# A change to a kernel

A Trainium2 kernel in raw Bass. Each change is traced through the code before it is run; then its result is given, and at the end why.

## The inputs

From the reference program:

~~~python
kernel_name = 'mk_lm_tower_d2_tok_ids256_r4_93718d'
~~~

The reference program's inputs, by name, type and shape:

~~~text
x: int32 [32, 512]
L0_tok_freq_bands: float32 [32]
L0_tok_w1: float32 [64, 128]
L0_tok_b1: float32 [128]
L0_tok_gamma: float32 [128]
L0_tok_beta: float32 [128]
L0_tok_w2: float32 [128, 64]
L0_tok_b2: float32 [64]
L0_attn_w_qkv: float32 [64, 192]
L0_attn_b_qkv: float32 [192]
L0_attn_w_proj: float32 [64, 64]
L0_attn_b_proj: float32 [64]
L0_ffn_router_w: float32 [8, 64]
L0_ffn_w1: float32 [8, 64, 64]
L0_ffn_b1: float32 [8, 64]
L0_ffn_w2: float32 [8, 64, 64]
L0_ffn_b2: float32 [8, 64]
L1_attn_Wqkv: float32 [64, 192]
L1_attn_bqkv: float32 [192]
L1_ffn_Wr: float32 [64, 8]
L1_ffn_br: float32 [8]
L1_ffn_W1: float32 [8, 64, 64]
L1_ffn_b1: float32 [8, 64]
L1_ffn_g1: float32 [8, 64]
L1_ffn_be1: float32 [8, 64]
L1_ffn_m1: float32 [8, 64]
L1_ffn_v1: float32 [8, 64]
L1_ffn_W2: float32 [8, 64, 64]
L1_ffn_b2: float32 [8, 64]
L1_ffn_g2: float32 [8, 64]
L1_ffn_be2: float32 [8, 64]
L1_ffn_m2: float32 [8, 64]
L1_ffn_v2: float32 [8, 64]
L1_ffn_Wo: float32 [8, 64, 64]
L1_ffn_bo: float32 [8, 64]
~~~

## The kernel

This version passes the check below. Parts that the changes do not touch are left out, as marked.

~~~python
from contextlib import ExitStack
import math
import numpy as np
import concourse.bass as bass
from concourse import mybir
F32 = mybir.dt.float32
F32R = mybir.dt.float32r
BF16 = mybir.dt.bfloat16
I32 = mybir.dt.int32
ALU = mybir.AluOpType
ACT = mybir.ActivationFunctionType
AX = mybir.AxisListType.X
NB, T, D = 32, 512, 64
NP = NB // 2
NQ = NB // 4
LAST = NP // 4 - 1
HID = 2 * D
NF = D // 2
NE = 8
EP = NE // 2
NH, DH = 8, 8
HL = NH // 2
ROUTES = 32
W_OUT, W_TURNED = 18, 17
KW, DIL = 31, 2
TG = T // DIL
QT = 32
NT = TG // QT
WIN = 64
LN_EPS = 1e-5
BN_EPS = 1e-3
NEG = -1.0e30
MIRROR_NORM = math.sqrt(2.0 / ((D ** -0.5 - 1.0) ** 2 + (D - 1.0) / D))
MIRROR_FIRST, MIRROR = (D ** -0.5 - 1.0) * MIRROR_NORM, D ** -0.5 * MIRROR_NORM
# ... lines 35 to 41 stand in the diff
_at = 0
for _name, _n in CONST_PARTS:
    CONST_AT[_name] = (_at, _n)
    _at += _n
CONST_COLS = _at
SECOND_CONST, THIRD_CONST = CONST_AT["cos"][0], CONST_AT["house"][0]
def constants():
    c = {}
    c["ident"] = np.eye(128)
    w = np.full(D, MIRROR)
    w[0] = MIRROR_FIRST
    c["house"] = np.kron(np.eye(2), np.eye(D) - np.outer(w, w))
# ... lines 54 to 63 stand in the diff
    c["mean128"] = np.full((128, 128), 1.0 / HID)
    t = np.arange(T)[:, None] * np.arange(NF)[None, :] % T * (2 * np.pi / T)
    dft = np.concatenate([np.cos(t), -np.sin(t)], 1)
    c["dft"] = dft.reshape(4, 128, 2 * NF).transpose(1, 0, 2).reshape(128, -1)
    step = np.float32(2.0 * np.pi / T)
    shift = (step * np.arange(T, dtype=np.float32)[None, :]) * np.arange(NF, dtype=np.float32)[:, None]
    shift = shift.astype(np.float64)
    c["cos"], c["sin"] = np.tile(np.cos(shift), (4, 1)), np.tile(np.sin(shift), (4, 1))
    c["group"] = np.kron(np.eye(4), np.ones((NF, 1)))
    c["own"] = np.tile(np.eye(NB), (4, 1))
# ... lines 74 to 98 left out
    return np.ascontiguousarray(np.concatenate([c[n] for n, _ in CONST_PARTS], 1).astype(np.float32))
class Buffers:
    pass
def allocate(nc, ctx):
    s = Buffers()
    def sb(name, shape, dt=F32):
        return ctx.enter_context(nc.sbuf_tensor(name, shape, dt))
    s.const = sb("const", [128, CONST_COLS])
# ... lines 107 to 118 left out
    s.a0_wqk = s.w_in[:, 0:256].rearrange("p (c n) -> p c n", c=2)
# ... lines 120 to 132 left out
    at = 0
# ... lines 134 to 142 left out
    s.rstd = sb("n_rstd", [128, NP // 4, T])
    s.n_sq, s.n_var, s.n_ln, s.n_rstd, s.n_z, s.n_zero, *s.n_hop = [ctx.enter_context(nc.semaphore("n_s_" + x)) for x in (
# ... lines 145 to 147 left out
    s.n_bc = [ctx.enter_context(nc.semaphore(f"n_s_bc{k}")) for k in range(4)]
# ... lines 149 to 162 left out
def const(s, name, rows=128):
    at, n = CONST_AT[name]
    return s.const[0:rows, at:at + n]
def col(s, name, k=0):
    return s.cols[:, COLS[name] + k:COLS[name] + k + 1]
def cols_of(s, name):
    return s.cols[:, COLS[name]:COLS[name] + WIDTH[name]]
# ... lines 170 to 175 stand in the diff
    for e2 in range(2):
        n = 64 * e2
        hf = slice(n, n + 64)
        for name, src in [("a0_bq", a["L0_attn_b_qkv"][0:D]), ("a0_bk", a["L0_attn_b_qkv"][D:2 * D]),
                          ("a0_bv", a["L0_attn_b_qkv"][2 * D:3 * D]), ("a0_bp", a["L0_attn_b_proj"]), ("a1_bq", a["L1_attn_bqkv"][0:D]),
# ... lines 181 to 209 left out
def prepare(nc, s, a):
    with ExitStack() as ctx:
        def sb(name, shape, dt=F32):
            return ctx.enter_context(nc.sbuf_tensor(name, shape, dt))
        def sem(name):
            return ctx.enter_context(nc.semaphore(name))
# ... lines 216 to 228 left out
        bias = sb("bias", [HID, NB])
# ... lines 230 to 232 left out
        ps = [ctx.enter_context(nc.psum_tensor(f"prep_ps{n}", [128, 512], F32)) for n in range(8)]
        p_signal, p_spec, p_phase, p_mag, p_w1, p_gram, p_bias_t, p_bias = ps
        zeroed, x_loaded, const_loaded, w1_loaded = sem("zeroed"), sem("x_loaded"), sem("const_loaded"), sem("w1_loaded")
        other_loaded = sem("other_loaded")
        dve, act, pe = sem("prep_dve"), sem("prep_act"), sem("prep_pe")
        block = ctx.enter_context(nc.Block())
# ... lines 239 to 243 left out
        others = [(col(s, "gamma"), column(a["L0_tok_gamma"])), (col(s, "beta"), column(a["L0_tok_beta"])), (s.tok_w2[:], a["L0_tok_w2"])]
# ... lines 245 to 272 left out
        def _(te):
            ident, ident32 = const(s, "ident"), const(s, "ident", NB)[:, 0:NB]
# ... lines 275 to 279 left out
            dft = const(s, "dft").rearrange("p (c n) -> p c n", c=4)
# ... lines 281 to 297 left out
        def _(ve):
# ... lines 299 to 304 left out
            group = const(s, "group").unsqueeze(1)
# ... lines 306 to 341 left out
            step(v.tensor_tensor(s.gram[:], p_gram[:, 0:128], const(s, "block"), ALU.mult))
# ... lines 343 to 381 left out
def nth(stage, pair):
    return NP * stage + pair + 1
def quad(stage, n):
    return NP // 4 * stage + n + 1
def square(nc, s, p):
    return nc.gpsimd.tensor_tensor(s.sq[p % 8][:], row(s.h, p), row(s.h, p), ALU.mult)
def variance(nc, s, n, bank, start=True, stop=True):
    at = CONST_AT["others"][0] + 6 - 2 * n
    for j in range(4):
        mm = nc.tensor.matmul(bank[32 * j:32 * j + 32, :], s.const[:, at:at + 32], s.sq[4 * (n % 2) + j][:], start=start, stop=stop, skip_group_check=True)
    return mm
def hop(sp, s, stage, tile):
    sp.dma_start(s.spread[stage, tile], s.rstd[:, tile, :]).then_inc(s.n_hop[tile], 16)
def hop_done(stage, tile):
    return 16 * (stage + 1 if tile == 0 else stage)
def spread(sp, s, stage, p, tile):
    for b in range(2):
# ... lines 399 to 405 stand in the diff
def done(n):
    return n + (1 + CREDITS)
def give_credits(eng, *semaphores):
    for sem in semaphores:
        eng.sem_inc(sem, CREDITS)
def row(t, n):
    return t[:, bass.ds(n, 1), :].rearrange("p a b -> p (a b)")
# ... lines 413 to 422 left out
        for lead, stage in stages:
# ... lines 424 to 432 left out
        for lead, stage in stages:
            if k + lead < last * unroll:
                stage(Step(turns, k + lead, unroll))
def unrolled(count, unroll, *stages):
    most = max(lead for lead, _ in stages)
    for n in range(-most, count):
        for lead, stage in stages:
            if 0 <= n + lead < count:
                stage(Step((n + lead) // unroll, (n + lead) % unroll, unroll))
# ... lines 442 to 444 left out
def turn_rows(nc, w, reflect, tmp, total, signal, waited, parts=range(4)):
# ... lines 446 to 453 left out
    if 2 in parts:
        v.wait_ge(signal, waited + 2)
        v.tensor_tensor(tmp, total.unsqueeze(2).broadcast_to([128, n, D]), wide, ALU.mult).then_inc(signal, 1)
# ... lines 457 to 459 left out
def token_features(nc, s, a, windows):
    with ExitStack() as ctx:
        def sb(name, shape, n=2, dt=F32):
            return [ctx.enter_context(nc.sbuf_tensor(f"tf_{name}{k}", shape, dt)) for k in range(n)]
        def ps(name, shape, n):
            return [ctx.enter_context(nc.psum_tensor(f"tf_{name}{k}", shape, F32)) for k in range(n)]
        def sem(name):
            return ctx.enter_context(nc.semaphore("tf_" + name))
        loads = later_loads(s, a)
        feat = [s.z[:, NP + q, :] for q in range(NQ)]
# ... lines 470 to 472 left out
        rstd = s.z[:, 14, :]
        tmp = s.z[:, NP + NQ:NP + NQ + 3, :].rearrange("p a (n d) -> p (a n) d", d=D)[:, 0:W_TURNED, :]
        split, own = sb("split", [64, T], 1, F32R)[0], sb("own", [64, NB, NF], 1, F32R)[0]
        squared, offset = sb("squared", [128, HID], 1)[0], sb("offset", [128, 1], 1)[0]
        total = sb("total", [128, W_TURNED + 2], 1)[0]
# ... lines 478 to 483 stand in the diff
        ROWS = NQ - 1
        uses = [("spread", 0), ("spread", 1)]
        for q in range(NQ):
            uses += [("out", p) for p in (2 * q - 2, 2 * q - 1) if p >= 0] + [("spread", n) for n in (q + 2,) if n < NQ]
        uses += [("out", NP - 2), ("out", NP - 1)]
        use = {what: n for n, what in enumerate(uses)}
        def bank(what):
            return p_m[use[what] % 3]
# ... lines 492 to 494 left out
        def _(sp):
            for dst, src in loads[EARLY_LOADS:]:
                sp.dma_start(dst, src, allow_slow_non_contiguous=True).then_inc(s.loaded, 16)
            sp.wait_ge(s.n_rstd, quad(0, LAST))
            hop(sp, s, 0, 0)
        @block.gpsimd
        def _(pool):
            nc.gpsimd.tensor_copy(own[:], const(s, "own", 64).unsqueeze(2).broadcast_to([64, NB, NF])).then_inc(s_own, 1)
            nc.gpsimd.tensor_tensor(bias_rows, s.bias_t[:].unsqueeze(1).broadcast_to([128, NQ, HID]),
                                    const(s, "batch").unsqueeze(2).broadcast_to([128, NQ, HID]), ALU.mult).then_inc(s_rows, 1)
# ... lines 505 to 512 left out
            for kind in range(4):
                nc.gpsimd.tensor_copy(s.winmask[:, :, kind, :], wm[:, kind, :].unsqueeze(1).broadcast_to([128, HL, WIN])).then_inc(s.n_zero, 1)
            nc.gpsimd.tensor_copy(s.ident_b[:], const(s, "ident")).then_inc(s.n_zero, 1)
            nc.gpsimd.tensor_copy(s.pick[:].rearrange("p s a b -> p (s a b)"), const(s, "pick")).then_inc(s.n_zero, 1)
            pool.wait_ge(s.n_zero, 10)
            for p in range(NP):
                pool.wait_ge(s_moved, use["out", p] + 1)
                if p >= 8:
                    pool.wait_ge(s.n_var, quad(0, p // 4 - 2))
# ... lines 522 to 526 left out
        def _(te):
            house = const(s, "house")
            nc.tensor.matmul(p_m[2][:, 0:1], house, col(s, "tok_b2"), start=True, stop=True, skip_group_check=True).then_inc(s_x, 1)
            at = CONST_AT["place"][0] + 28
            def variance_of(q):
                te.wait_ge(s_prod, q + 1)
                for j in range(4):
                    mm = nc.tensor.matmul(p_var[32 * j:32 * j + 32, :], s.const[:, at - 4 * q:at - 4 * q + 32], prod[q % 2], start=(q == 0), stop=(q == NQ - 1),
                                          skip_group_check=True)
                mm.then_inc(s_var, 1)
            for q in range(NQ):
# ... lines 538 to 540 left out
                nc.tensor.matmul(q_bank(q), s.gram[:], feat[q], start=True, stop=True, skip_group_check=True).then_inc(s_q, 1)
# ... lines 542 to 547 left out
            def spread_of(q):
                claim(("spread", q))
                nc.tensor.matmul(bank(("spread", q))[:], own[:, 4 * q:4 * q + 4, :].rearrange("p j f -> p (j f)"), split[:],
                                 start=True, stop=True, skip_group_check=True).then_inc(s_m, 1)
# ... lines 552 to 569 left out
            def token_variance(n):
                te.wait_ge(s.n_sq, nth(0, 4 * n + 3))
                variance(nc, s, n, p_var, n == 0, n == LAST).then_inc(s.n_var, 1)
# ... lines 573 to 590 left out
            nc.tensor.matmul(p_z[0][:, 0, :], house, s.w_in[:], start=True, stop=True, skip_group_check=True).then_inc(s_x, 1)
            out_of(NP - 1)
            nc.tensor.matmul(p_z[1][:, 1, 128:129], house, col(s, "a0_bp"), start=True, stop=False, skip_group_check=True)
            nc.tensor.matmul(p_z[1][:, 1, 128:129], s.a0_wp.rearrange("p b d -> p (b d)"), col(s, "a0_bv"), start=False, stop=True, skip_group_check=True)
            nc.tensor.matmul(p_z[1][:, 1, 0:128], house, s.a1_wvk.rearrange("p m d -> p (m d)"), start=True, stop=True, skip_group_check=True).then_inc(s_x, 1)
# ... lines 596 to 601 stand in the diff
            for q in range(NQ):
                if q >= 2:
                    sc.wait_ge(s_feat, q - 1)
                nc.scalar.activation(part[q % 2], const(s, "cos"), ACT.Identity, scale=s.phase[:, 0, q:q + 1]).then_inc(s_part, 1)
            sc.wait_ge(s_var, NQ)
            sc.wait_ge(s_offset, 3)
            nc.scalar.activation(rstd, p_var[:], ACT.Ln, bias=offset[:]).then_inc(s_ln, 1)
            sc.wait_ge(s_ln, 1)
            nc.scalar.activation(rstd, rstd, ACT.Exp, scale=-0.5).then_inc(s_rstd, 1)
            sc.wait_ge(s_rstd, 1)
            sc.preload_act_table_set("gelu_and_others")
            for p in range(NP):
# ... lines 614 to 616 left out
                nc.scalar.activation(g[p % 4], p_z[p % 2][:], ACT.Gelu, scale=col(s, "gamma"), bias=col(s, "beta")).then_inc(s_g, 1)
            sc.preload_act_table_set("natural_log_exp_and_others")
            sc.wait_ge(s.n_var, quad(0, LAST))
            nc.scalar.activation(s.rstd[:, 0, :], p_var[:], ACT.Ln, bias=s.eps[:]).then_inc(s.n_ln, 1)
            sc.wait_ge(s.n_ln, 1)
            nc.scalar.activation(s.rstd[:, 0, :], s.rstd[:, 0, :], ACT.Exp, scale=-0.5).then_inc(s.n_rstd, 4)
        @block.vector
        def _(ve):
# ... lines 625 to 627 left out
                v.scalar_tensor_tensor(out=feat[q], in0=const(s, "sin"), scalar=s.phase[:, 1, q:q + 1], in1=part[q % 2],
                                       op0=ALU.mult, op1=ALU.add).then_inc(s_feat, 1)
            def products(q):
                ve.wait_ge(s_q, q + 1)
# ... lines 632 to 648 left out
            v.tensor_copy(col(s, "tok_b2"), p_m[2][:, 0:1]).then_inc(s_fetched, 1)
            turn_rows(nc, s.tok_w2[:].unsqueeze(1), const(s, "reflect"), tmp[:, 0:1, :], total[:, W_TURNED:W_TURNED + 1], s_turned, 0)
            ve.wait_ge(s_rstd, 1)
            v.tensor_copy(split[:], rstd[0:64, :]).then_inc(s_split, 1)
            ve.wait_ge(s_split, 1)
            v.tensor_tensor(split[32:64, :], rstd[32:64, :], split[32:64, :].bitcast(F32), ALU.subtract).then_inc(s_split, 1)
            def scale(q):
                what = ("spread", q)
                ve.wait_ge(s_m, use[what] + 1)
                v.tensor_tensor(feat[q], bank(what)[:], feat[q], ALU.mult).then_inc(s_moved, 1)
            def tokens(p):
                what = ("out", p)
                ve.wait_ge(s_m, use[what] + 1)
                v.tensor_scalar(row(s.h, p), bank(what)[:], col(s, "tok_b2"), None, ALU.add).then_inc(s_moved, 1)
# ... lines 663 to 683 left out
            kept = const(s, "kept")
            ve.wait_ge(s_x, 2)
            v.tensor_scalar(s.w_in[:], p_z[0][:, 0, :], kept, None, ALU.mult).then_inc(s_fetched, 1)
            ve.wait_ge(s_x, 3)
            v.tensor_copy(col(s, "a0_bp"), p_z[1][:, 1, 128:129]).then_inc(s_fetched, 1)
            v.tensor_scalar(s.a1_wvk.rearrange("p m d -> p (m d)"), p_z[1][:, 1, 0:128], kept, None, ALU.mult).then_inc(s_fetched, 1)
            turn_rows(nc, s.a1_bvk[:, 0:1, :], const(s, "reflect"), tmp[:, 0:1, :], total[:, W_TURNED + 1:W_TURNED + 2], s_turned, 2 * TURNED)
            ve.wait_ge(s_x, 4)
# ... lines 692 to 697 stand in the diff
    with ExitStack() as ctx:
        def sb(name, shape, dt=F32, n=2):
            return [ctx.enter_context(nc.sbuf_tensor(f"na_{name}{k}", shape, dt)) for k in range(n)]
        def ps(name, shape, n=1):
            return [ctx.enter_context(nc.psum_tensor(f"na_{name}{k}", shape, F32)) for k in range(n)]
        def sem(name):
            return ctx.enter_context(nc.semaphore("na_" + name))
        TURNS = 2 * NP
        GROUPS = 2 * 2 * HL
        kblk = [s.z[:, NP + HL * k:NP + HL * k + HL, :].rearrange("p h (two t) -> p h two t", two=2) for k in range(2)]
        q, kk = sb("q", [128, 2, TG]), sb("k", [128, 2, TG])
        e = [s.z[:, NP + 12 + 2 * k:NP + 14 + 2 * k, :].rearrange("p a (g w) -> p (a g) w", w=WIN) for k in range(2)]
        et, rowmax = sb("et", [128, GROUPS // 2, 128]), sb("rowmax", [128, GROUPS])
        rden = sb("rden", [128, GROUPS, 2], n=1)[0]
        on = [s.z[:, NP + 8 + k, :].rearrange("p (a b c d) -> p a b c d", a=2, b=2, c=2) for k in range(2)]
        ot = [s.z[:, NP + 10 + k, :].rearrange("p (two t) -> p two t", two=2) for k in range(2)]
        p_s = ps("ps", [128, 2, HL, 2, WIN], 2)
# ... lines 715 to 720 stand in the diff
            give_credits(pool, s_blk)
            def keys_by_head(at):
# ... lines 723 to 737 stand in the diff
                if p >= 8:
                    pool.wait_ge(s.n_var, quad(1, p // 4 - 2))
                square(nc, s, p).then_inc(s.n_sq, 1)
                if p >= 4:
                    pool.wait_ge(s.n_bc[p % 4], spread_done(1, p - 4))
                    scaled(nc.gpsimd, s, p - 4).then_inc(s.n_z, 1)
            n = [0]
            def step(ins):
                ins.then_inc(s_derived, 1)
                n[0] += 1
                pool.wait_ge(s_derived, n[0])
            def derive(at):
                if at.n == 2:
                    pool.wait_ge(s.bn_ready, 4)
                    derive_norm_scale(nc, s, step)
                if at.n in (3, 4):
                    derive_norm(nc, s, step, str(at.n - 2), (slice(0, NE), slice(NE, NE + EP))[at.n - 3])
                if at.n == 5:
# ... lines 756 to 766 stand in the diff
            for n in range(NP // 4):
                sp.wait_ge(s.n_rstd, quad(1, n))
                hop(sp, s, 1, n)
                if n < NP // 4 - 1:
                    sp.wait_ge(s.n_hop[n], hop_done(1, n))
                    for p in range(4 * n, 4 * n + 4):
                        sp.wait_ge(s.n_z, nth(1, p - 4))
                        spread(sp, s, 1, p, n)
        @block.tensor
        def _(te):
            give_credits(te, s_q, s_k, s_v, s_score, s_et, s_o, s_ot, s_out)
            def keys(at):
                if at.k == 0:
                    j = at.of(2)
                    te.wait_ge(s.n_z, nth(0, j))
# ... lines 782 to 795 stand in the diff
                    window_values(at)
# ... lines 797 to 803 stand in the diff
                        te.wait_ge(s.n_rstd, quad(1, (j - 6) // 4))
                else:
                    te.wait_ge(s_qd, done(min(j + 1, NP - 1)))
                    te.wait_ge(s_h, done(j - 2))
                for t in range(NT // 2):
                    for half in range(2):
                        first = par + DIL * window_start(t + NT // 2 * half)
                        window = row(s.z, j)[:, first:first + DIL * (WIN - 1) + 1:DIL]
                        mm = nc.tensor.matmul(p_m[WIN * half:WIN * half + WIN, 128 * t:128 * t + 128], window, s.a0_wv,
                                              start=True, stop=True, skip_group_check=True)
                mm.then_inc(s_v, 1)
            def turn(at):
                if at.k == 1:
                    j = at.of(2)
                    te.wait_ge(s_on, done(at.n))
                    te.wait_ge(s_vd, done(min(2 * j + 3, TURNS - 1)))
# ... lines 820 to 825 left out
            def project(at):
                if at.k == 1:
                    j = at.of(2)
                    te.wait_ge(s_otd, done(j))
                    te.wait_ge(s_kd, done(min(j + 3, NP - 1)))
                    te.wait_ge(s_vd, done(min(2 * j + 4, TURNS - 1)))
                    nc.tensor.matmul(p_m[:], s.a0_wp.rearrange("p b d -> p (b d)"), ot[j % 2].rearrange("p a b -> p (a b)"), start=True, stop=True).then_inc(s_out, 1)
            def scores(at):
                j, par = at.of(2), at.k
                te.wait_ge(s_diff, done(2 * at.n - 1))
# ... lines 836 to 841 stand in the diff
                    kind = (0, 1, 1, 2)[c]
                    nc.tensor.matmul(p_s[b][QT * c:QT * c + QT, f], s.ident_b[r, r], s.winmask[r, :, kind:kind + 2, :],
                                     start=True, stop=False, skip_group_check=True)
                for half, c, b, f in tiles:
                    r = slice(32 * (2 * b + f), 32 * (2 * b + f) + 32)
                    t = 4 * half + c
                    w = window_start(t)
                    mm = nc.tensor.matmul(p_s[b][QT * c:QT * c + QT, f, :, half, :], q[j % 2][r, par, t * QT:t * QT + QT],
                                          kblk[j % 2][r, :, par, w:w + WIN], start=False, stop=True, skip_group_check=True)
                mm.then_inc(s_score, 1)
            def transposes(b):
                def stage(at):
# ... lines 854 to 856 left out
                        mm = nc.tensor.transpose(p_t[:, c, :], e[b][:, 2 * c:2 * c + 2, :].rearrange("p h w -> p (h w)"), const(s, "ident"))
                    mm.then_inc(s_et, 1)
                return stage
            def values(b):
                def stage(at):
                    j, par = at.of(2), at.k
# ... lines 863 to 866 left out
                    for head in range(NH):
                        at_col = (b * NH + head) * 18
                        for t in range(4):
                            mm = nc.tensor.matmul(p_o[QT * t:QT * t + QT, at_col:at_col + 18], et[b][:, head, QT * t:QT * t + QT],
                                                  v[j % 2][:, par * 4 + t, b, head, :], start=True, stop=True, skip_group_check=True)
                    mm.then_inc(s_o, 1)
                return stage
            def spreads(at):
                if at.n % 8 == 7:
                    n = at.n // 8
# ... lines 877 to 883 stand in the diff
        def _(sc):
            sc.preload_act_table_set("natural_log_exp_and_others")
            give_credits(sc, s_qd, s_kd, s_vd, s_e, s_etd, s_otd)
            sc.wait_ge(s.bn_ready, 2)
            nc.scalar.activation(s.bn_scale, s.bn_var, ACT.Ln).then_inc(s.bn_ready, 1)
            sc.wait_ge(s.bn_ready, 3)
            nc.scalar.activation(s.bn_scale, s.bn_scale, ACT.Exp, scale=-0.5).then_inc(s.bn_ready, 1)
            def fetch_queries(at):
                if at.k == 1:
# ... lines 893 to 907 stand in the diff
                    fetch_values(at)
            def fetch_values(at):
                j, par = at.of(2), at.k
                sc.wait_ge(s_v, done(at.n))
                sc.wait_ge(s_o, done(2 * (at.n - 4) + 1))
                for c in range(2):
                    hf = slice(WIN * c, WIN * c + WIN)
                    out = v[j % 2][hf, par * 4:par * 4 + 4, :, :, DH * c:DH * c + DH]
                    ins = nc.scalar.activation(out.rearrange("p t b h d -> p (t b h) d"), p_m[hf, :].rearrange("p (x d) -> p x d", d=DH), ACT.Copy)
                ins.then_inc(s_vd, 1)
            def exponential(b):
                def stage(at):
                    sc.wait_ge(s_diff, done(2 * at.n + b))
                    nc.scalar.activation(e[b], e[b], ACT.Exp, scale=float(DH) ** -0.5).then_inc(s_e, 1)
                return stage
            def fetch(b):
                def stage(at):
                    sc.wait_ge(s_et, done(2 * at.n + b))
                    sc.wait_ge(s_o, done(2 * (at.n - 1) + b))
                    nc.scalar.activation(et[b][:], p_t[:], ACT.Copy).then_inc(s_etd, 1)
                return stage
            def fetch_output(at):
                if at.k == 1:
# ... lines 931 to 933 left out
                    nc.scalar.activation(ot[j % 2].rearrange("p a b -> p (a b)"), p_m[:], ACT.Copy).then_inc(s_otd, 1)
            def deviations(at):
                if at.n % 8 == 7:
                    n = at.n // 8
                    sc.wait_ge(s.n_var, quad(1, n))
                    sc.wait_ge(s.n_z, nth(0, NP - 1))
# ... lines 940 to 950 stand in the diff
                    scored = p_s[b][:].rearrange("p f h a w -> p (f h a) w")
                    nc.vector.tensor_reduce(rowmax[b][:], scored, AX, ALU.max).then_inc(s_max, 1)
                    ve.wait_ge(s_max, done(2 * at.n + b))
                    ve.wait_ge(s_et, done(2 * (at.n - 1) + b))
                    nc.vector.tensor_tensor(e[b], scored, rowmax[b][:].unsqueeze(2).broadcast_to([128, GROUPS, WIN]), ALU.subtract).then_inc(s_diff, 1)
                return stage
            def normalise(at):
                j, par = at.of(2), at.k
# ... lines 959 to 963 left out
                nc.vector.tensor_tensor(on[j % 2][:, par].rearrange("p a b (h d) -> p (b h) a d", d=DH),
                                        o[:, :, 0:16].rearrange("p g (c d) -> p g c d", c=2),
                                        rden[:].unsqueeze(3).broadcast_to([128, GROUPS, 2, DH]), ALU.mult).then_inc(s_on, 1)
# ... lines 967 to 974 left out
def fetch_swapped(sp, s, p):
    half = [slice(0, 64), slice(64, 128)]
    for x in range(2):
        sp.dma_start(s.swapped[p % 2][half[x], :], row(s.z, p)[half[1 - x], :]).then_inc(s.n_swapped[p % 2], 16)
def mixture_of_experts(nc, s):
    with ExitStack() as ctx:
        def sb(name, shape, dt=F32, n=2):
            return [ctx.enter_context(nc.sbuf_tensor(f"me_{name}{k}", shape, dt)) for k in range(n)]
        def ps(name, shape, n=1):
            return [ctx.enter_context(nc.psum_tensor(f"me_{name}{k}", shape, F32)) for k in range(n)]
# ... lines 985 to 1000 left out
        s_zero, s_hz, s_t, s_ct, s_parts, s_w1, s_c, s_g, s_gw, s_w2, s_even, s_odd = [
            ctx.enter_context(nc.semaphore("me_" + x)) for x in ("zero", "hz", "t", "ct", "s_parts", "w1", "c", "g", "gw", "w2", "s_even", "s_odd")]
        block = ctx.enter_context(nc.Block())
# ... lines 1004 to 1015 left out
        def _(pool):
            nc.gpsimd.memset(ct_in[:], 0.0).then_inc(s_zero, 1)
            give_credits(pool, s_hz)
            def rescale(stage, p):
                pool.wait_ge(s.n_bc[p % 4], spread_done(stage, p))
                scaled(nc.gpsimd, s, p).then_inc(s.n_z, 1)
            def after(at):
# ... lines 1023 to 1031 left out
                nc.gpsimd.tensor_tensor(row(s.h, p), row(s.h, p), even[at.k][:], ALU.add).then_inc(s_hz, 1)
                pool.wait_ge(s_odd, done(p))
                pool.wait_ge(s_hz, done(2 * p))
                nc.gpsimd.tensor_tensor(row(s.h, p), row(s.h, p), odd[at.k][:], ALU.add).then_inc(s_hz, 1)
# ... lines 1036 to 1040 left out
                    nc.gpsimd.tensor_scalar(even[1][:], row(s.z, NP - 1), const(s, "kept"), None, ALU.mult).then_inc(s_hz, 1)
# ... lines 1042 to 1078 left out
                        mm = nc.tensor.transpose(p_r[:, tile * 128:tile * 128 + 128], logits_t[:, tile * 128:tile * 128 + 128], const(s, "ident"))
# ... lines 1080 to 1091 left out
                        mm = nc.tensor.transpose(p_r[:, t * 128:t * 128 + 128], ct_in[:, t, part, :, :, :].rearrange("p b j n -> p (b j n)"), const(s, "ident"))
# ... lines 1093 to 1137 left out
        def _(sc):
# ... lines 1139 to 1162 left out
            def fetch(at):
                if at.k % 8 == 0:
                    sc.wait_ge(s_t, done(at.of(8)))
                    sc.wait_ge(s_w2, done(at.n - 13))
                    nc.scalar.activation(ct_parts[at.of(8) % 2][:], p_r[:], ACT.Copy).then_inc(s_parts, 1)
# ... lines 1168 to 1184 left out
        def _(ve):
# ... lines 1186 to 1191 left out
            def router(at):
# ... lines 1193 to 1259 left out
                if at.k == 15:
                    link(21)
                    v.tensor_copy(parts[:, :, :, :, NE:2 * NE], by_place(middle))
                    for b in range(2):
                        ins = v.tensor_tensor(parts[:, :, b, :, 2 * NE:3 * NE], by_place(weights)[:, :, b], by_place(middle)[:, :, b], ALU.subtract)
# ... lines 1265 to 1285 left out
                    nc.vector.scalar_tensor_tensor(out=even[slot][:], in0=row(s.z, i), scalar=const(s, "kept"), in1=p_y[:, 0, :],
                                                   op0=ALU.mult, op1=ALU.add).then_inc(s_even, 1)
            unrolled(EP * NP, 16, (3, weigh), (2, residual), (AHEAD, router))
CHUNK = 128
CHUNKS = T // CHUNK
def decayed_attention(nc, s):
    with ExitStack() as ctx:
        def sb(name, shape, n=2):
            return [ctx.enter_context(nc.sbuf_tensor(f"da_{name}{k}", shape, F32)) for k in range(n)]
        def ps(name, shape):
            return ctx.enter_context(nc.psum_tensor("da_" + name, shape, F32))
        swapped = s.swapped
        q, kk, qd = sb("q", [128, T]), sb("k", [128, T]), sb("qd", [128, T - CHUNK])
# ... lines 1299 to 1302 left out
        s_zero, s_qk, s_qkd, s_v, s_vd, s_qd, s_s, s_sm, s_w, s_st, s_state, s_y, s_h = [
            ctx.enter_context(nc.semaphore("da_" + x)) for x in ("zero", "qk", "qkd", "v", "vd", "s_qd", "s", "s_sm", "w", "st", "state", "y", "h")]
        block = ctx.enter_context(nc.Block())
# ... lines 1306 to 1309 left out
        def _(sp):
            def fetch(at):
                if at.n >= 2:
                    sp.wait_ge(s_qk, done(at.n - 2))
                    sp.wait_ge(s.n_z, nth(2, at.n))
                    fetch_swapped(sp, s, at.n)
# ... lines 1316 to 1334 left out
            def after(at):
# ... lines 1336 to 1340 left out
        def _(pool):
# ... lines 1342 to 1350 left out
            def after(at):
# ... lines 1352 to 1370 left out
        def _(te):
# ... lines 1372 to 1388 left out
            def scores(at):
# ... lines 1390 to 1422 left out
            def after(at):
# ... lines 1424 to 1432 left out
        def _(sc):
# ... lines 1434 to 1443 left out
            def fetch(at):
                k = at.k
                sc.wait_ge(s_qk, done(at.n))
                sc.wait_ge(s_s, done(at.n - 2))
                sc.wait_ge(s_qd, done(at.n - 2))
                nc.scalar.activation(q[k][:], p_qk[:, 0, :], ACT.Identity, bias=col(s, "a1_bq"))
                nc.scalar.activation(kk[k][:], p_qk[:, 1, :], ACT.Identity, bias=col(s, "a1_bk")).then_inc(s_qkd, 1)
# ... lines 1451 to 1456 left out
            def after(at):
# ... lines 1458 to 1462 left out
        def _(ve):
            give_credits(ve, s_vd, s_sm, s_st, s_h)
            ve.sem_inc(s_state, 2 * CREDITS)
            def values(at):
# ... lines 1467 to 1470 left out
                bias = [s.a1_bvk[:, m, :].unsqueeze(1).broadcast_to([128, 2 * CHUNKS, D]) for m in range(2)]
# ... lines 1472 to 1480 left out
            def states(at):
                ve.wait_ge(s_w, done(at.n))
                ve.wait_ge(s_y, done(at.n - 1))
                for b in range(2):
                    ins = nc.vector.tensor_copy(state[half[b], 0, half[b]], p_w[half[b], 0:D])
                ins.then_inc(s_state, 1)
                for j in range(1, CHUNKS - 1):
                    ve.wait_ge(s_state, 2 * at.n + (2 * CREDITS + j))
                    for b in range(2):
                        ins = nc.vector.scalar_tensor_tensor(out=state[half[b], j, half[b]], in0=state[half[b], j - 1, half[b]], scalar=float(np.float32(ALPHA)) ** CHUNK,
# ... lines 1491 to 1497 left out
def soft_router(nc, s):
    with ExitStack() as ctx:
        def sb(name, shape):
            return ctx.enter_context(nc.sbuf_tensor("sr_" + name, shape, F32))
        def ps(name):
            return ctx.enter_context(nc.psum_tensor("sr_" + name, [128, T], F32))
        def sem(name):
            return ctx.enter_context(nc.semaphore("sr_" + name))
# ... lines 1506 to 1509 left out
        s_scale, s_shift, s_near, s_z, s_sums, s_summed, s_logits, s_link, s_exp, s_zero, s_copies, s_turned, s_by_expert, s_wide, s_weights, s_shifted = [
            sem(x) for x in ("scale", "shift", "near", "z", "sums", "summed", "logits", "link", "exp", "zero", "copies", "turned", "by_expert", "wide", "weights", "shifted")]
        block = ctx.enter_context(nc.Block())
        ENDS = range(4 * LAST, NP)
        def group(j):
# ... lines 1515 to 1525 left out
                mm = nc.tensor.matmul(p_wide[j][:], const(s, "near")[group(j), :], s.rstd[group(j), LAST, :], start=True, stop=True, skip_group_check=True)
# ... lines 1527 to 1531 left out
            nc.tensor.matmul(p_scale[:], const(s, "mean128"), s.bn_diag[:].rearrange("p e n -> p (e n)"), start=True, stop=True).then_inc(s_scale, 1)
# ... lines 1533 to 1547 left out
                mm = nc.tensor.transpose(p_sums[:, c * 128:c * 128 + 128], copies[:, c, :, :].rearrange("p j n -> p (j n)"), const(s, "ident"))
# ... lines 1549 to 1601 left out
def soft_experts(nc, s, out):
    with ExitStack() as ctx:
        def sb(name, shape, n=2):
            return [ctx.enter_context(nc.sbuf_tensor(f"se_{name}{k}", shape, F32)) for k in range(n)]
        def ps(name, shape, n=1):
            return [ctx.enter_context(nc.psum_tensor(f"se_{name}{k}", shape, F32)) for k in range(n)]
        swapped, FETCHED = s.swapped, 16 * NP
        a1, a2 = sb("a1", [128, 2, T]), sb("a2", [128, 2, T])
        odd, res, rows = sb("odd", [128, T]), sb("res", [128, T]), sb("rows", [128, 2, 4, D])
        total, along, first_of = [sb(x, [128, 4, 2]) for x in ("total", "along", "first")]
        p_1, p_2, p_y, p_t = ps("p1", [128, T], 3), ps("p2", [128, 2, T])[0], ps("py", [128, 2, T])[0], ps("pt", [128, T])[0]
        s_w1, s_a1, s_w2, s_a2, s_wo, s_shifted, s_even, s_odd, s_res, s_t, s_rows = [
            ctx.enter_context(nc.semaphore("se_" + x)) for x in (
                "w1", "s_a1", "w2", "s_a2", "wo", "shifted", "s_even", "s_odd", "s_res", "t", "s_rows")]
        s_total, s_along, s_first = [ctx.enter_context(nc.semaphore("se_" + x)) for x in ("s_total", "s_along", "s_first")]
        s_out = [ctx.enter_context(nc.semaphore(f"se_out{k}")) for k in range(2)]
        block = ctx.enter_context(nc.Block())
# ... lines 1619 to 1668 left out
                        mm = nc.tensor.transpose(p_t[:, c * 128:c * 128 + 128], res[slot][:, c::4], const(s, "ident"))
# ... lines 1670 to 1737 left out
        def _(sp):
            for x in s_out:
                sp.sem_inc(x, 16)
            def fetch(at):
                if at.n >= 2:
                    sp.wait_ge(s_w1, done(EP * at.n - (EP + 1)))
                    fetch_swapped(sp, s, at.n)
# ... lines 1745 to 1781 left out
~~~

## The check

Each version is built for the chip and then run in the instruction-level simulator with its race detector on. The run must end, and the outputs must be finite and agree with the reference within bounds. A version can fail by a data race, a semaphore race, a deadlock, NaN or inf, wrong values, a read of memory that it has not written, or a refusal by the build. The simulator fills memory that was never written with NaN and refuses most reads of bytes that still belong to an earlier tile.

## Change 1, to the kernel above

~~~diff
--- before.py
+++ after.py
@@ -35,7 +35,7 @@
 ALPHA = 0.99
 def window_start(t):
     return min(max(t * QT - KW // 2, 0), TG - WIN)
-CONST_PARTS = [("ident", 128), ("dft", 4 * 2 * NF), ("group", 4), ("block", 128), ("cos", T), ("sin", T), ("own", 32), ("place", 60), ("batch", NQ), ("house", 128), ("reflect", D), ("others", 38), ("kept", 1), ("near", 128), ("half_of", 38), ("mean128", 128),
+CONST_PARTS = [("ident", 128), ("dft", 4 * 2 * NF), ("group", 4), ("block", 128), ("cos", T), ("sin", T), ("own", 32), ("place", 60), ("batch", NQ), ("house", 128), ("reflect", D), ("others", 38), ("kept", 1), ("near", 128), ("near_first", 128), ("half_of", 38), ("mean128", 128),
                ("decay", 128), ("chunk_q", 128), ("chunk_k", 1), ("winmask", 4 * WIN), ("headmask", HL), ("vmask", 18), ("rank", NE), ("route_mean", NE),
                ("pick", 2 * EP * 128)]
 CONST_AT = {}
@@ -54,10 +54,10 @@
     c["reflect"] = np.broadcast_to(w, (128, D))
     c["others"] = np.zeros((128, 38))
     c["kept"] = (np.arange(128)[:, None] % D > 0) * 1.0
-    near = np.zeros((4, 32, 2, D))
+    near, near_first = np.zeros((4, 32, 2, D)), np.zeros((4, 32, 2, D))
     for b in range(2):
-        near[:, 2 * LAST + b, b, :] = 1.0
-    c["near"] = near.reshape(128, 128)
+        near[:, 2 * LAST + b, b, :] = near_first[:, b, b, :] = 1.0
+    c["near"], c["near_first"] = near.reshape(128, 128), near_first.reshape(128, 128)
     c["half_of"] = np.zeros((128, 38))
     c["half_of"][0:D, 6] = c["half_of"][D:, 7] = 1.0
     c["others"][1:D, 6] = c["others"][D + 1:, 7] = 1.0 / D
@@ -170,6 +170,7 @@
 def column(ap):
     return ap.rearrange("(p a) -> p a", a=1)
 EARLY_LOADS = 14
+NEAR = 2
 def later_loads(s, a):
     experts = lambda t, e: t.rearrange("p (e d) -> p e d", e=e)
     loads = []
@@ -399,7 +400,10 @@
         r = 32 * (p % 4) + 2 * (p // 4) + b
         sp.dma_start(s.bc[p % 4][64 * b:64 * b + 64, :], s.spread[stage, tile, r].partition_broadcast(D)).then_inc(s.n_bc[p % 4], 16)
 def spread_done(stage, p):
-    return 32 * (NP // 4 * stage + p // 4 + 1)
+    return 32 * (NP // 4 * stage + p // 4 + (p % 4 >= NEAR))
+def near_of(nc, s, p, bank):
+    rows = slice(32 * p, 32 * p + 32)
+    return nc.tensor.matmul(bank[:], const(s, "near_first")[rows, :], s.rstd[rows, 0, :], start=True, stop=True, skip_group_check=True)
 def scaled(eng, s, p):
     return eng.tensor_tensor(row(s.z, p), row(s.h, p), s.bc[p % 4][:], ALU.mult)
 CREDITS = 16
@@ -478,6 +482,7 @@
         p_z, p_m, p_var = ps("pz", [128, 2, T], 2), ps("pm", [128, T], 3), ps("pvar", [128, T], 1)[0]
         s_part, s_feat, s_q, s_prod, s_var, s_offset, s_ln, s_rstd, s_split, s_own, s_rows, s_x, s_turned, s_fetched = [sem(x) for x in (
             "s_part", "s_feat", "q", "s_prod", "var", "s_offset", "ln", "s_rstd", "s_split", "s_own", "s_rows", "x", "turned", "fetched")]
+        s_near = sem("s_near")
         s_m, s_moved, s_z, s_g = [sem(x) for x in ("m", "moved", "z", "s_g")]
         block = ctx.enter_context(nc.Block())
         TURNED = 4
@@ -596,6 +601,8 @@
             nc.tensor.matmul(p_z[0][:, 1, :], house, s.moe_w1[:].rearrange("p e d -> p (e d)"), start=True, stop=True, skip_group_check=True).then_inc(s_x, 1)
             token_variance(LAST)
             nc.tensor.matmul(p_z[1][:, 0, :], house, s.f1_w1[:].rearrange("p e d -> p (e d)"), start=True, stop=True, skip_group_check=True).then_inc(s_x, 1)
+            te.wait_ge(s.n_rstd, quad(0, LAST))
+            near_of(nc, s, 0, p_m[0]).then_inc(s_near, 1)
         @block.scalar
         def _(sc):
             sc.preload_act_table_set("natural_log_exp_and_others")
@@ -692,6 +699,8 @@
             v.tensor_scalar(s.moe_w1[:].rearrange("p e d -> p (e d)"), p_z[0][:, 1, :], kept, None, ALU.mult).then_inc(s_fetched, 1)
             ve.wait_ge(s_x, 5)
             v.tensor_scalar(s.f1_w1[:].rearrange("p e d -> p (e d)"), p_z[1][:, 0, :], kept, None, ALU.mult).then_inc(s_fetched, 1)
+            ve.wait_ge(s_near, 1)
+            v.tensor_tensor(row(s.z, 0), p_m[0][:], row(s.h, 0), ALU.mult).then_inc(s.n_z, 1)
 def window_buffers(nc, ctx):
     return [ctx.enter_context(nc.sbuf_tensor(f"na_v{k}", [128, NT, 2, NH, 18], F32)) for k in range(2)]
 def neighbourhood_attention(nc, s, v):
@@ -715,6 +724,8 @@
         p_t, p_o, p_m = ps("pt", [128, GROUPS // 2, 128])[0], ps("po", [128, 512])[0], ps("pm", [128, 512])[0]
         s_q, s_qd, s_k, s_kd, s_blk, s_v, s_vd, s_score, s_max, s_diff, s_e, s_et, s_etd, s_o, s_rden, s_on, s_ot, s_otd, s_out, s_h, s_derived = [
             sem(x) for x in ("q", "qd", "k", "kd", "blk", "v", "vd", "score", "max", "diff", "e", "et", "etd", "o", "rden", "on", "ot", "otd", "out", "h", "derived")]
+        s_first, s_near = sem("s_first"), sem("near")
+        p_first = p_t[:, 0:4, :].rearrange("p g c -> p (g c)")
         block = ctx.enter_context(nc.Block())
         @block.gpsimd
         def _(pool):
@@ -723,15 +734,16 @@
                 j = at.n
                 pool.wait_ge(s_kd, done(j))
                 pool.wait_ge(s_score, done(2 * j - 3))
-                for h in range(HL):
+                for h in range(HL if j > 0 else HL // 2):
                     ins = nc.gpsimd.tensor_tensor(kblk[j % 2][:, h, :, :], kk[j % 2][:],
                                                   const(s, "headmask")[:, h:h + 1].unsqueeze(2).broadcast_to([128, 2, TG]), ALU.mult)
                 ins.then_inc(s_blk, 1)
             def before(at):
                 if at.n < NP // 2:
                     for p in (2 * at.n, 2 * at.n + 1):
-                        pool.wait_ge(s.n_bc[p % 4], spread_done(0, p))
-                        scaled(nc.gpsimd, s, p).then_inc(s.n_z, 1)
+                        if p >= NEAR:
+                            pool.wait_ge(s.n_bc[p % 4], spread_done(0, p))
+                            scaled(nc.gpsimd, s, p).then_inc(s.n_z, 1)
             def after(at):
                 p = at.n
                 pool.wait_ge(s_h, done(p))
@@ -756,11 +768,17 @@
                     derive_diagonal(nc, s, step)
                 if at.n in (6, 7):
                     derive_shared(nc, s, step, at.n - 6)
-            unrolled(NP, 2, (5, before), (0, after), (4, keys_by_head), (0, derive))
+            def first_keys_by_head(at):
+                if at.n < 2:
+                    keys_by_head(at)
+            def next_keys_by_head(at):
+                if at.n >= 2:
+                    keys_by_head(at)
+            unrolled(NP, 2, (5, before), (5, first_keys_by_head), (0, after), (4, next_keys_by_head), (0, derive))
         @block.sync
         def _(sp):
             sp.wait_ge(s.n_hop[0], hop_done(0, 0))
-            for p in range(NP):
+            for p in range(NEAR, NP):
                 if p >= 4:
                     sp.wait_ge(s.n_z, nth(0, p - 4))
                 spread(sp, s, 0, p, 0)
@@ -782,14 +800,22 @@
                     te.wait_ge(s_vd, done(2 * j - 2))
                     te.wait_ge(s_otd, done(j - 3))
                     nc.tensor.matmul(p_m[:], s.a0_wqk[:, 1, :], row(s.z, j), start=True, stop=True).then_inc(s_k, 1)
+                    if j == 0:
+                        near_of(nc, s, 1, p_o).then_inc(s_near, 1)
             def queries(at):
                 if at.k == 1:
                     j = at.of(2)
+                    if j == 0:
+                        nc.tensor.matmul(p_first, s.a0_wqk[:, 0, :], row(s.z, j), start=True, stop=True).then_inc(s_q, 1)
+                        return
                     te.wait_ge(s_kd, done(j))
                     te.wait_ge(s_h, done(j - 3))
                     nc.tensor.matmul(p_m[:], s.a0_wqk[:, 0, :], row(s.z, j), start=True, stop=True).then_inc(s_q, 1)
+            def first_values(at):
+                if at.n == 0:
+                    window_values(at)
             def even_values(at):
-                if at.k == 0:
+                if at.k == 0 and at.n > 0:
                     window_values(at)
             def odd_values(at):
                 if at.k == 1:
@@ -797,7 +823,9 @@
             def window_values(at):
                 j, par = at.of(2), at.k
                 te.wait_ge(s_vd, done(at.n - 1))
-                if par == 0:
+                if at.n == 0:
+                    te.wait_ge(s_kd, done(0))
+                elif par == 0:
                     te.wait_ge(s_qd, done(j))
                     te.wait_ge(s_otd, done(j - 2))
                     if j >= 6:
@@ -836,6 +864,8 @@
                 if par == 0:
                     te.wait_ge(s_qd, done(j))
                     te.wait_ge(s_blk, done(j))
+                    if j == 0:
+                        te.wait_ge(s_first, 1)
                 tiles = [(half, c, b, f) for half in range(2) for c in range(4) for b in range(2) for f in range(2)]
                 for _, c, b, f in tiles[:16]:
                     r = slice(32 * (2 * b + f), 32 * (2 * b + f) + 32)
@@ -877,7 +907,7 @@
                     te.wait_ge(s.n_sq, nth(1, 4 * n + 3))
                     te.wait_ge(s_otd, done(min(4 * n + 4, NP - 1)))
                     variance(nc, s, n, p_m).then_inc(s.n_var, 1)
-            unrolled(TURNS, 2, (4, scores), (4, even_values), (6, queries),
+            unrolled(TURNS, 2, (4, scores), (4, even_values), (6, queries), (5, first_values),
                      (3, transposes(1)), (3, values(0)), (6, keys), (4, odd_values),
                      (3, values(1)), (4, transposes(0)), (1, project), (2, turn), (0, spreads))
         @block.scalar
@@ -893,15 +923,19 @@
                     j = at.of(2)
                     sc.wait_ge(s_q, done(j))
                     sc.wait_ge(s_score, done(2 * j - 3))
-                    nc.scalar.activation(q[j % 2][:], p_m[:].rearrange("p (t two) -> p two t", two=2), ACT.Identity, bias=col(s, "a0_bq")).then_inc(s_qd, 1)
+                    made = p_m[:] if j > 0 else p_first
+                    nc.scalar.activation(q[j % 2][:], made.rearrange("p (t two) -> p two t", two=2), ACT.Identity, bias=col(s, "a0_bq")).then_inc(s_qd, 1)
             def fetch_keys(at):
                 if at.k == 0:
                     j = at.of(2)
                     sc.wait_ge(s_k, done(j))
                     sc.wait_ge(s_blk, done(j - 2))
                     nc.scalar.activation(kk[j % 2][:], p_m[:].rearrange("p (t two) -> p two t", two=2), ACT.Identity, bias=col(s, "a0_bk")).then_inc(s_kd, 1)
+            def fetch_first_values(at):
+                if at.n == 0:
+                    fetch_values(at)
             def fetch_even_values(at):
-                if at.k == 0:
+                if at.k == 0 and at.n > 0:
                     fetch_values(at)
             def fetch_odd_values(at):
                 if at.k == 1:
@@ -940,11 +974,17 @@
                     nc.scalar.activation(s.rstd[:, n, :], p_m[:], ACT.Ln, bias=s.eps[:]).then_inc(s.n_ln, 1)
                     sc.wait_ge(s.n_ln, 2 + n)
                     nc.scalar.activation(s.rstd[:, n, :], s.rstd[:, n, :], ACT.Exp, scale=-0.5).then_inc(s.n_rstd, 1)
-            unrolled(TURNS, 2, (4, fetch_even_values), (6, fetch_queries), (3, fetch(1)), (4, exponential(0)),
+            unrolled(TURNS, 2, (4, fetch_even_values), (6, fetch_queries), (5, fetch_first_values), (3, fetch(1)), (4, exponential(0)),
                      (6, fetch_keys), (4, fetch_odd_values), (4, exponential(1)), (4, fetch(0)), (2, fetch_output), (0, deviations))
         @block.vector
         def _(ve):
             give_credits(ve, s_max, s_diff, s_rden, s_on, s_h)
+            ve.wait_ge(s_near, 1)
+            nc.vector.tensor_tensor(row(s.z, 1), p_o[:], row(s.h, 1), ALU.mult).then_inc(s.n_z, 1)
+            ve.wait_ge(s_kd, done(0))
+            for h in range(HL // 2, HL):
+                ins = nc.vector.tensor_tensor(kblk[0][:, h, :, :], kk[0][:], const(s, "headmask")[:, h:h + 1].unsqueeze(2).broadcast_to([128, 2, TG]), ALU.mult)
+            ins.then_inc(s_first, 1)
             def maximum(b):
                 def stage(at):
                     ve.wait_ge(s_score, done(at.n))
~~~

### Trace

1. Hunks in order.
 - `CONST_PARTS` gains `near_first` (128 columns, 512 bytes per partition of `const`), and `constants` fills it.
 - `NEAR = 2`. `spread_done` changes its count on `n_bc[0]` and `n_bc[1]`. `near_of` is a new matmul from `s.rstd[rows, 0, :]`.
 - `token_features`: semaphore `s_near`, a PE matmul into `p_m[0]`, and a DVE multiply into `s.z` row 0 that increments `s.n_z`.
 - `neighbourhood_attention`: `s_first`, `s_near` and `p_first` (part of `p_t`).
 - Pool makes 2 of 4 heads for j=0, skips p=0,1, and moves its first two key stages earlier. SP spreads from p=2.
 - PE: `near_of(…, 1, p_o)`, query 0 into `p_first`, values of turn 0 one turn earlier, and a wait on `s_first`.
 - ACT: matching fetches. DVE: row 1 of `z` with `s.n_z`, then heads 2 and 3 of `kblk[0]`.

2. Does `near_of` select the right rows? Spread uses `r = 32 * (p % 4) + 2 * (p // 4) + b`: p=0 gives rows 0,1 and p=1 gives 32,33. `near_first[:, b, b, :] = 1.0` puts a one at row b of each 32-row group for output columns 64b to 64b+63. With rows 32p..32p+31 the product is rstd row b of the group, broadcast over 64 partitions. Other rows hold finite rstd, multiplied by 0. Output is 512 fp32, one bank; operands start at partition 0 or 32. This closes. `near_first` lies after `house`, in the same third constants part; the load lines are left out. The space total cannot be formed, and growth is 512 bytes.

3. Do the `n_bc` counts agree? For k=0, stage 0 now spreads p=4,8,12, counts 32, 64, 96; `spread_done(0,4)` = 32*(0+1+0) = 32. Stage 1, p=0: 32*(4+0+0) = 128 = 96+32. For k=2, `spread_done(0,2)` = 32, as before. The deficit of 32 carries through all later stages in the same formula.

4. Is `p_m[0]` free in `token_features`? There are 24 uses; bank 0 last holds use 21, `("out", 13)`, read by DVE `tokens(13)`. PE waits `s.n_rstd` 4, which ACT gives after `s.n_var` 4, which follows `s.n_sq` nth(0,15)=16, and Pool's squares wait `s_moved` for every out. The reader is done. DVE then waits `s_near` and reads the bank. Row 0 of `h` was written by DVE long before this chain. Whether row 0 of `z` holds `part`, `prod` or `g` is in lines left out; their PE and ACT uses precede the matmul on this chain.

5. PSUM in attention. `p_t` is 8*128 fp32, two banks, and `p_first` is exactly the first. PE writes it at n=-5 (`queries`, at.n=1), ACT reads it and raises `s_qd` to 17. `scores(0)` at n=-4 waits `s_qd` done(0)=17, and `transposes(0)` follows on PE, so `p_t` is not reused early. `p_o` gets `near_of(1)` at n=-6; DVE reads it and later raises `s_first`, for which `scores(0)` waits; `values(0)` comes at n=-3. Safe.

6. `p_m` order and deadlock. n=-6: keys 0. ACT fetches, `s_kd`=17. n=-5: query 0, then values 0 waits `s_vd` done(-1)=16 (credits) and `s_kd` 17. ACT: fetch query 0, fetch values 0, `s_vd`=17. n=-4: scores 0, then keys 1 waits `s_vd` done(0)=17. Pool at n=-5 waits `s_kd` 17 and raises `s_blk` to 17; DVE waits `s_near` and `s_kd`, and raises `s_first`. No cycle. A middle trip, j=2: keys wait `s_vd` done(2), given by values of turn 2, issued earlier on PE. Unchanged in kind. Last trips are untouched.

7. `kk[0]` is now read by DVE too, but `fetch_keys(2)` waits only `s_blk` of Pool. Can ACT overwrite it under DVE? It also waits `s_k` done(2), from PE keys 2 at n=-2, behind `scores(0)` with `te.wait_ge(s_first, 1)`. Closed. `kblk[0]` at j=2 is written by Pool after `s_score` done(1), likewise behind `s_first`.

8. `s.n_z` now has two writers: DVE for p=0,1 and Pool from p=2. Formerly Pool alone raised it in order. Is p=1 ordered before p=2? DVE: `ve.wait_ge(s_near, 1)`, multiply, `.then_inc(s.n_z, 1)`. Pool: n=-5 skips p=0,1, then `keys_by_head` waits `s_kd` 17 and `s_score` done(-3)=14; n=-4 waits `n_bc[2]` 32 and does `scaled(... 2).then_inc(s.n_z, 1)`. `s_kd` comes from ACT after keys 0; `s_near` comes from PE after the separate later matmul. `n_bc[2]` comes from SP, which for p=2 waits only `n_hop[0]`. Neither Pool wait includes the DVE multiply, and the multiply waits for nothing of Pool. The two increments from 1 are unordered.

9. Which waits notice? PE keys 1 waits `n_z` 2 at n=-4, but has already passed `s_first`, which DVE raises after its row-1 multiply on its FIFO, so PE is covered on data. SP is not: at p=5, `sp.wait_ge(s.n_z, nth(0, p - 4))` is `n_z >= 2`. It can be met by DVE's p=1 or by Pool's p=2. SP has no other wait on DVE: p=4 waits only `n_z` 1 (row 0, earlier block). At p=6 the wait for 3 can be met by {0,1,2} or {0,2,3}.

10. Does this harm data? `bc[1]` has no stage-0 reader before p=5, and any three increments include p=2, since Pool goes in order, so `bc[2]` at p=6 is safe. Any four include p=3. No bytes go wrong; the values would be right. The ambiguity itself remains: the wait for 2 is met by different increments from two unordered engines, which the check lists as a semaphore race. In likely timing DVE comes first, since Pool does two head multiplies before p=2, but nothing enforces it.

11. Remaining: `deviations` waits `n_z` 16, all rows, before it rewrites `rstd` tile 0, and the matmul readers precede it. New operands are legal: DVE takes one PSUM input, Pool only SBUF, PE writes PSUM.

12. Weighing: values, banks and progress close. The single open fault is `s.n_z` shared by DVE p=1 and Pool p=2, with SP's wait for 2 unable to tell them apart. Forecast: the race detector reports a semaphore race on `n_z`; the remaining doubt is whether it accepts a case where the data are safe either way.

Verdict before the run: it fails with a semaphore race (chance of passing: 27 in 100).

### Result

The version failed with a semaphore race.

~~~text
SemaphoreRace: SP (I-1062) waits for semaphore $106 n_s_z >= 2, which can be met by Pool (I-831) (incremented it to 2) and also by Pool (I-831) (incremented it to 2), Pool (I-833) (incremented it to 4): on hardware the wait may pass after either.
~~~

## Trying a fix

Steps 8 to 10 found this fault. In the message, SP I-1062 waits `n_s_z >= 2`; Pool I-831, likely row 2, raises it to 2, and I-833, likely row 3, to 4, so DVE's row 1 came between them. Pool's first increment must follow DVE's second; ordering Pool there serves every wait.

~~~diff
--- before.py
+++ after.py
@@ -742,4 +742,6 @@
                 if at.n < NP // 2:
                     for p in (2 * at.n, 2 * at.n + 1):
+                        if p == NEAR:
+                            pool.wait_ge(s.n_z, nth(0, NEAR - 1))
                         if p >= NEAR:
                             pool.wait_ge(s.n_bc[p % 4], spread_done(0, p))
~~~

Only the two DVE increments can bring `n_z` to 2, since Pool's own come after its new wait. SP's waits for 2, 3 and 4 then have one fixed set of increments each, and the total stays 16. The DVE multiply waits only for `s_near`, which PE raises after keys 0 without Pool, so no cycle forms. No space is added. What remains is a fault in left-out lines or one that this race hid. Chance of passing: 85 in 100.

The patched version passed the check.

The pass confirms that Pool's wait before row 2 removes the race and that no second fault lay behind it in the simulator; the patched version was not run on a chip. The patch cures the fault for the check with a real ordering. It gives up one overlap: Pool's row 2 can no longer run ahead of DVE's row 1. The I-831 and I-833 rows are inferred from the counts and from Pool's order, since no printed line numbers the instructions.

## Why change 1 failed

The rule comes from the check's message: a counted wait may not be met by different sets of increments. An increment that the wait does not count is safe when it is ordered after the wait, or after the increments that the wait counts. Before the change Pool made every stage-0 increment in order, which met that rule. The bytes stay right either way, by the printed lines, as step 10 argues.

On a chip. Only the checker objects to this; by the code and the pages no harm to the result on a chip follows (not run).

The trace in hindsight. The forecast was right, and by the true cause. Steps 8 and 9 decided it. The recount confirms nth(0, 1) = 2, done(-3) = 14, 24 bank uses with use 21 being `("out", 13)`, and the 128 count of stage 1.

Step 10's guess, "In likely timing DVE comes first", is false for the simulated run. The message has Pool bring the count to 2, so only row 0 had been counted before it and DVE's row 1 came later. The verdict did not rest on that guess.

Step 12's doubt whether the checker tolerates a harmless ambiguity is settled: it does not. Steps 2 and 4 left the `near_first` load and the layout of row 0 of `z` to lines left out; the patched version passed with both unchanged.

To carry over. When part of a counted sequence moves to another engine but keeps the same semaphore, check every wait for an intermediate count: an increment that it does not count is safe when it is ordered after the wait, or after the increments that it counts. Where the moved part comes first, one way is to let the old engine's first increment wait for the new engine's last one, as here. Without such an order a wait can be met by different sets of increments, even when the data are safe.
